# A change to a kernel

A Trainium2 kernel in raw Bass. Each change is traced through the code before it is run; then its result is given, and at the end why.

## The inputs

The reference program's inputs, by name, type and shape:

~~~text
x: float32 [64, 128, 256]
ctx_1024: float32 [64, 128, 256]
L0_attn_W_q: float32 [256, 256]
L0_attn_b_q: float32 [256]
L0_attn_W_k: float32 [256, 256]
L0_attn_b_k: float32 [256]
L0_attn_W_v: float32 [256, 256]
L0_attn_b_v: float32 [256]
L0_attn_W_o: float32 [256, 256]
L0_attn_b_o: float32 [256]
L0_attn_k_sample_idx: int32 [34]
L0_xattn_Wq: float32 [256, 256]
L0_xattn_Wk: float32 [256, 256]
L0_xattn_Wv: float32 [256, 256]
L0_ffn_gate_w: float32 [8, 256]
L0_ffn_gate_b: float32 [8]
L0_ffn_w1: float32 [8, 256, 256]
L0_ffn_b1: float32 [8, 256]
L0_ffn_w2: float32 [8, 256, 256]
L0_ffn_b2: float32 [8, 256]
L0_ffn_w3: float32 [8, 256, 256]
L0_ffn_b3: float32 [8, 256]
~~~

## The kernel

This version passes the check below. Parts that the changes do not touch are left out, as marked.

~~~python
import concourse.bass as bass
from concourse import mybir
from contextlib import ExitStack
B, L, D, H, U, NE = 64, 128, 256, 16, 34, 8
DH = D // H
NC = D // 128
HQ = 4
NQ = H // HQ
UM = U + 1
HS = 32
TS = 4
TR = TS * 128
# ... lines 13 to 22 left out
GONE = -3.0e38
def decoder_block(nc, x, ctx, wq, bq, wk, bk, wv, bv, wo, bo, sidx, xwqT, xwkT, xwvT,
# ... lines 25 to 28 left out
    ALU, ACT, AX = mybir.AluOpType, mybir.ActivationFunctionType, mybir.AxisListType.X
    st = ExitStack()
    with st:
# ... lines 32 to 35 left out
        bank = [st.enter_context(nc.psum_tensor(f"bank{i}", [128, 512], f32)) for i in range(8)]
# ... lines 37 to 39 left out
        m0, m1, m2 = bank[5], bank[6], bank[7]
        ident = sb("ident", [128, 128])
        hmask = sb("hmask", [128, HQ])
        iota8 = sb("iota8", [128, NE])
        kcol = sb("kcol", [128, 1])
        mean_w = sb("mean_w", [128, 128])
        epsc = sb("epsc", [128, 1])
        mhalf = sb("mhalf", [128, 1])
        wq_s, wo_s = sb("wq_s", [128, NC, D]), sb("wo_s", [128, NC, D])
        wkv_s = sb("wkv_s", [128, NC, 2 * D])
        xwq_s, xwk_s, xwv_s = (sb(n, [128, NC, D]) for n in ("xwq_s", "xwk_s", "xwv_s"))
# ... lines 51 to 53 left out
        samp = sb("samp", [128, UM])
# ... lines 55 to 64 left out
        xnT = sb("xnT", [128, NC, L])
        ktok = sb("ktok", [128, D])
        kT = sb("kT", [128, NC, L])
        qT = {"b": sb("qT", [128, 2, NC, L]), "d": sb("xqT", [128, 2, NC, L])}
        kbd = {"b": sb("kbd", [128, 2, NC, HQ, L]), "d": sb("xkbd", [128, 2, NC, HQ, L])}
        vh = {"b": sb("vh", [128, 2, H, HS]), "d": sb("xvh", [128, 2, H, HS])}
        mean_v = sb("mean_v", [128, 2, D])
        ksbd = sb("ksbd", [128, NC, HQ, UM])
        smax = sb("smax", [128, H])
        mtok = sb("mtok", [128, 2, H])
        mT = [sb("mT0", [32, L]), sb("mT1", [32, L])]
        top8 = sb("top8", [32, 8])
# ... lines 77 to 86 left out
        ctxT = sb("ctxT", [128, NC, L])
        xn2, xn2T = sb("xn2", [128, D]), sb("xn2T", [128, NC, L])
# ... lines 89 to 103 left out
        both = sb("both", [128, 2, NE], bf16)
        before = sb("before", [128, 2, NE], bf16)
# ... lines 106 to 131 left out
        S = {}
        def s(name):
            if name not in S:
                S[name] = sem(name)
            return S[name]
# ... lines 137 to 140 left out
        ANY = 1 << 20
        def is_int(v):
            return isinstance(v, int)
        def on(t):
            return not is_int(t) or 0 <= t < B
        def on2(j):
            return not is_int(j) or 0 <= j < B // 2
        def ge(eng, name, v, most=B):
            if is_int(v):
                v = min(v, most)
                if v <= 0:
                    return
            eng.wait_ge(s(name), v)
        def alone(eng):
            eng.sem_inc(s("passed"), 1)
# ... lines 156 to 190 left out
        def _(sp):
# ... lines 192 to 197 left out
            sp.dma_start(wkv_s[:, :, 0:D], wk.rearrange("(c p) n -> p c n", p=128)).then_inc(s("const_in"), 16)
            sp.dma_start(wkv_s[:, :, D:2 * D], wv.rearrange("(c p) n -> p c n", p=128)).then_inc(s("const_in"), 16)
            for dst, src in ((xwq_s, xwqT), (xwk_s, xwkT), (xwv_s, xwvT)):
                sp.dma_start(dst[:, :, :], src.rearrange("(c p) n -> p c n", p=128)).then_inc(s("const_in"), 16)
            with nc.allow_non_contiguous_dma(reason="small vectors, once"):
# ... lines 203 to 205 left out
                for dst, src, n in ((bk_s, bk, D), (bv_s, bv, D), (bo_s, bo, D), (idx_i, sidx, U)):
                    sp.dma_start(dst[:, :], src.rearrange("(a n) -> a n", a=1).to_broadcast([128, n])).then_inc(s("const_in"), 16)
# ... lines 208 to 229 left out
            def tile_in(i, q):
# ... lines 231 to 241 left out
                sp.dma_start(b3r[:, q, :], b3[bass.ds(e, 1), :].to_broadcast([128, D])).then_inc(s(f"tile_in{q}"), 16)
# ... lines 243 to 255 left out
        def _(pool):
            pool.memset(mean_w[:, :], 1.0 / L)
            pool.memset(epsc[:, :], EPS)
            pool.memset(mhalf[:, :], -0.5)
            for k in "bd":
                pool.memset(vh[k][:, :, :, :], 0.0).then_inc(s("zeroed"), 1)
            pool.wait_ge(s("zeroed"), 2)
            for k in "bd":
                pool.memset(vh[k][:, :, :, DH:DH + 1], 1.0).then_inc(s("ones_set"), 1)
# ... lines 265 to 267 left out
            pool.memset(padrow[:, :, 0:D], 0.0)
            pool.memset(padrow[:, :, D:RW], NOWHERE)
            pool.memset(top2[:, :], GONE).then_inc(s("pool_const"), 1)
# ... lines 271 to 276 left out
            def blocks(k, src, name, t, p):
                ge(pool, f"{name}_kT", t + 1)
                ge(pool, f"{k}_scores", 4 * t - 4, 4 * B)
                pool.tensor_tensor(kbd[k][:, p, :, :, :],
                                   src[:, :, :].unsqueeze(2).to_broadcast([128, NC, HQ, L]),
                                   hmask[:, :].unsqueeze(1).unsqueeze(3).to_broadcast([128, NC, HQ, L]),
                                   ALU.mult).then_inc(s(f"{k}_keys"), 1)
            pool.wait_ge(s("const_in"), 16 * CONST)
            def step(u, i, par):
                t, p = u - 3, parity(par, 3)
                if on(t):
# ... lines 288 to 292 left out
                    ge(pool, "k_sel", j + 1)
                    ge(pool, "a_mean", t + 1)
                    ge(pool, "c_context", t)
                    pool.tensor_tensor(umean[:, :].rearrange("p (h d) -> p h d", h=H),
                                       mean_v[:, p, :].rearrange("p (h d) -> p h d", h=H),
                                       nsel[:, p, :].unsqueeze(2).to_broadcast([128, H, DH]),
                                       ALU.mult).then_inc(s("c_umean"), 1)
                j = i - 4
                if par == 0 and on2(j):
# ... lines 302 to 304 left out
                    alone(pool)
# ... lines 306 to 321 left out
                if on(u - 1):
                    blocks("b", kT, "a", u - 1, parity(par, 1))
                if on(t):
                    blocks("d", xkT, "e", t, p)
                if par == 0 and on2(j):
                    ge(pool, "f_rows", j + 1)
                    ge(pool, "f_slot", j + 1)
                    alone(pool)
# ... lines 330 to 334 left out
            def tile_out(i, q):
                ge(pool, "y_ready", i * 2 + 2, ANY)
                ge(pool, "x_dest", i + 1, ANY)
                ge(pool, "y_out", i * (16 * TS), ANY)
                alone(pool)
# ... lines 340 to 345 left out
        def _(act):
            act.wait_ge(s("const_in"), 16 * CONST)
            act.wait_ge(s("pool_const"), 1)
            def exp(k, t, g):
                ge(act, f"{k}_shifted", 4 * t + g + 1, 4 * B)
                act.activation(pr[k][:, :, :], pr[k][:, :, :], ACT.Exp, scale=DH ** -0.5).then_inc(s(f"{k}_probs"), 1)
            def copy_T(k, t, g):
                ge(act, f"{k}_probsT", 4 * t + g + 1, 4 * B)
                ge(act, f"{k}_pv", 4 * t + g, 4 * B)
                act.activation(prT[k][:, :, :], ps_at[:, :].rearrange("p (j l) -> p j l", j=HQ), ACT.Copy)\
                    .then_inc(s(f"{k}_prT"), 1)
            def copy_o(k, t, name):
                ge(act, f"{k}_pv", 4 * t + 4, 4 * B)
                ge(act, f"{name}_oT_turned", t)
                act.activation(oT[k][:, :, :], ps_o[k][:, :].rearrange("p (g l) -> p g l", g=NQ), ACT.Copy)\
                    .then_inc(s(f"{k}_oT"), 1)
            def two(src):
                return src[:, 0:NC * L].rearrange("p (c l) -> p c l", c=NC)
            def step(u, i, par):
                q = quads(u)
                tA, pA, tC, pC, tG = u - 1, parity(par, 1), u - 3, parity(par, 3), u - 5
                j = i - 1
                topk = par == 1 and on2(j)
                jF = (i - 3) if par else (i - 4)
# ... lines 370 to 384 stand in the diff
                        ge(act, "a_transposed", tA + 1)
                        ge(act, "a_projected", tA)
                        act.activation(xnT[:, :, :], two(m0), ACT.Copy).then_inc(s("a_xnT"), 1)
                    if m == 2 and on(tC):
                        ge(act, "e_transposed", tC + 1)
                        ge(act, "e_projected", tC)
                        act.activation(cT[:, :, :], two(m2), ACT.Copy).then_inc(s("e_cT"), 1)
                    if m == 2 and on(tG):
                        copy_o("d", tG, "g")
                    if m == 3 and on(tA):
                        ge(act, "a_projected", tA + 1)
                        ge(act, "b_scores", 4 * tA - 4, 4 * B)
                        for c in range(NC):
# ... lines 398 to 411 stand in the diff
                        ge(act, "e_projected", tC + 1)
                        ge(act, "d_keys", tC)
                        act.activation(xkT[:, :, :], two(m2), ACT.Relu).then_inc(s("e_kT"), 1)
                        ge(act, "d_pv", 4 * tC - 4, 4 * B)
                        act.activation(vh["d"][:, pC, :, 0:DH], m2[:, 256:512].rearrange("p (h d) -> p h d", h=H),
                                       ACT.Relu).then_inc(s("d_values"), 1)
                    if m == 2 and par == 0 and on2(jF):
                        ge(act, "f_shifted", jF + 1)
                        act.activation(pe_[:, :, :], lg[:, :, :], ACT.Exp).then_inc(s("f_exp"), 1)
                    if m == 7 and par == 1 and on2(jF):
                        ge(act, "f_gated", jF + 1)
                        ge(act, "f_back", jF)
                        act.activation(lgT[:, :], m1[0:NE, 0:2 * L], ACT.Identity, bias=gb_s[:, 0:1]).then_inc(s("f_lgT"), 1)
                    if on(q[m - 1][1]):
                        copy_T(*q[m - 1])
                    if on(q[m][1]):
                        exp(*q[m])
                    if m == 7 and on(tC):
                        ge(act, "c_xn_turned", tC + 1)
                        ge(act, "c_queried", tC)
                        act.activation(xn2T[:, :, :], two(m1), ACT.Copy).then_inc(s("c_xnT"), 1)
# ... lines 433 to 438 stand in the diff
                    for c in range(NC):
                        ge(act, "x_turned", i * 2 + c + 1, ANY)
                        if c == 0:
                            ge(act, "h1_out", i * 2, ANY)
                        act.activation(x3T[c], bank[6 + c][:, :], ACT.Copy).then_inc(s("x_T"), 1)
                def first(i, q):
                    ge(act, "h1_out", i * 2 + 1, ANY)
                    ge(act, "h2_out", i * 2, ANY)
                    act.activation(h1[:, 0, :], bank[0][:, :], ACT.Relu, bias=wt[:, q, 3 * WL:3 * WL + 1]).then_inc(s("h1_0"), 1)
                if is_int(i) and i == 0:
# ... lines 449 to 451 left out
                more = not is_int(i) or i + 1 < NT
                if more:
                    turned(i + 1, (q + 1) % TB)
                ge(act, "h2_out", i * 2 + 1, ANY)
                ge(act, "h3_out", i * 2, ANY)
# ... lines 457 to 461 left out
            def group_out(g, q):
                ge(act, "added", g + 1, ANY)
# ... lines 464 to 468 left out
        def _(dve):
# ... lines 470 to 473 left out
            dve.tensor_scalar(idx_n[:, :], idx_f[:, :], 0.0, float(L), ALU.is_lt, ALU.mult).then_inc(s("idx"), 1)
# ... lines 475 to 477 left out
            dve.tensor_scalar(idx_n[:, :], idx_f[:, :], 0.0, float(L - 1), ALU.max, ALU.min).then_inc(s("idx"), 1)
            dve.wait_ge(s("idx"), 4)
            dve.tensor_scalar(samp[:, 0:U], idx_n[:, :], kcol[:, 0:1], None, ALU.is_equal).then_inc(s("idx"), 1)
            dve.wait_ge(s("idx"), 5)
            dve.reduce_sum(smax[:, 0:1], samp[:, 0:U], AX).then_inc(s("idx"), 1)
# ... lines 483 to 496 stand in the diff
                ge(dve, f"{name}_stats", t + 1)
                alone(dve)
                dve.bn_aggr(ag[:, :], stt[:, :]).then_inc(s(f"{name}_aggr"), 1)
            def tile(t):
                return xall[:, bass.ds(t, 1), :].rearrange("p b n -> p (b n)")
            def heads(ap):
                return ap.rearrange("p (h d) -> p h d", h=H)
            def step(u, i, par):
                q = quads(u)
                tA, pA, tC, pC, tG = u - 1, parity(par, 1), u - 3, parity(par, 3), u - 5
                j = i - 1
                topk = par == 1 and on2(j)
# ... lines 509 to 516 stand in the diff
                        dve.reduce_max(gm[:, :], L8, AX).then_inc(s("f_gm"), 1)
                        ge(dve, "f_gm", jF + 1)
                        dve.tensor_tensor(lg[:, :, :], L8, gm[:, :].unsqueeze(2).to_broadcast([128, 2, NE]), ALU.subtract)\
                            .then_inc(s("f_shifted"), 1)
                    if m == 2 and gate:
                        ge(dve, "f_exp", jF + 1)
                        dve.reduce_sum(gs[:, :], pe_[:, :, :], AX).then_inc(s("f_gsum"), 1)
# ... lines 524 to 526 left out
                        dve.tensor_tensor(probs[:, :, :], pe_[:, :, :], gr[:, :].unsqueeze(2).to_broadcast([128, 2, NE]),
                                          ALU.mult).then_inc(s("f_p"), 1)
                        ge(dve, "f_p", jF + 1)
                        dve.tensor_copy(weigh[:, bass.ds(jF * 2, 2), :], probs[:, :, 0:2]).then_inc(s("f_weigh"), 1)
                        alone(dve)
# ... lines 532 to 534 left out
                    if m == 3 and gate:
                        ge(dve, "f_top", jF + 1)
                        alone(dve)
# ... lines 538 to 543 left out
                        dve.tensor_tensor(oh[:, :, :, :].rearrange("p b k e -> p (b k) e"),
                                          iota8[:, :].unsqueeze(1).to_broadcast([128, 4, NE]),
                                          pf2[:, :, :].rearrange("p b k -> p (b k)").unsqueeze(2).to_broadcast([128, 4, NE]),
# ... lines 547 to 550 left out
                    if m == 6 and gate:
                        ge(dve, "f_pos", jF + 1)
                        dve.tensor_tensor(posE[:, :, :], m1[:, 0:2 * NE].rearrange("p (b e) -> p b e", b=2),
                                          row0[:, :].unsqueeze(1).to_broadcast([128, 2, NE]), ALU.add).then_inc(s("f_posE"), 1)
                        ge(dve, "f_posE", jF + 1)
                        for b in range(2):
                            last = dve.tensor_tensor(ohp[:, b, :, :], oh[:, b, :, :],
                                                     posE[:, b:b + 1, :].to_broadcast([128, 2, NE]), ALU.mult)
                        last.then_inc(s("f_ohp"), 1)
                        ge(dve, "f_ohp", jF + 1)
                        dve.reduce_sum(slot_f[:, :, :].rearrange("p b k -> p (b k)"),
                                       ohp[:, :, :, :].rearrange("p b k e -> p (b k) e"), AX).then_inc(s("f_slotf"), 1)
                        ge(dve, "f_slotf", jF + 1)
                        ge(dve, "dispatched", jF * 64, ANY)
                        dve.tensor_copy(slot[:, :, :], slot_f[:, :, :]).then_inc(s("f_slot"), 1)
                    if m == 7 and gate:
                        ge(dve, "f_norm", jF * 2 + 2)
                        ge(dve, "f_rstd", jF * 2 + 2)
                        for b in range(2):
                            for k in range(2):
                                dve.tensor_scalar(xrow[:, b, k, 0:D], tile(jF * 2 + b),
# ... lines 572 to 577 stand in the diff
                        dve.tensor_tensor(ktok[:, :], m0[:, 0:D], bk_s[:, :], ALU.add).then_inc(s("a_ktok"), 1)
                        ge(dve, "b_pv", 4 * tA - 4, 4 * B)
# ... lines 580 to 603 stand in the diff
                        ge(dve, "k_sel_turned", j + 1)
                        ge(dve, "c_umean", 2 * j)
                        dve.tensor_copy(sel[:, :, :], m2[:, 0:32].rearrange("p (b h) -> p b h", b=2)).then_inc(s("k_sel1"), 1)
                        dve.tensor_scalar(nsel[:, :, :], m2[:, 0:32].rearrange("p (b h) -> p b h", b=2), -1.0, 1.0,
                                          ALU.mult, ALU.add).then_inc(s("k_sel"), 1)
                    if m == (3 if par else 2) and on(tC):
                        jC = (i - 1) if par else (i - 2)
                        O = m1[:, :].rearrange("p (h e) -> p h e", h=H)
                        ge(dve, "c_oT_turned", tC + 1)
                        dve.reciprocal(rden[:, :], O[:, :, DH]).then_inc(s("c_rden"), 1)
                        ge(dve, "c_rden", tC + 1)
                        ge(dve, "k_sel", jC + 1)
                        dve.tensor_tensor(wsel[:, :], rden[:, :], sel[:, pC, :], ALU.mult).then_inc(s("c_wsel"), 1)
                        ge(dve, "c_wsel", tC + 1)
                        dve.tensor_tensor(heads(ctxa[:, :]), O[:, :, 0:DH],
                                          wsel[:, :].unsqueeze(2).to_broadcast([128, H, DH]), ALU.mult)\
                            .then_inc(s("c_scaled"), 1)
                        ge(dve, "c_scaled", tC + 1)
                        ge(dve, "c_umean", tC + 1)
                        ge(dve, "c_ctx_turned", tC)
                        dve.tensor_tensor(ctxv[:, :], ctxa[:, :], umean[:, :], ALU.add).then_inc(s("c_context"), 1)
                    if m == 3 and on(tG):
                        O = m2[:, :].rearrange("p (h e) -> p h e", h=H)
                        ge(dve, "g_oT_turned", tG + 1)
                        dve.reciprocal(xrden[:, :], O[:, :, DH]).then_inc(s("g_rden"), 1)
                        ge(dve, "g_rden", tG + 1)
                        dve.tensor_tensor(heads(xatt[:, :]), O[:, :, 0:DH],
                                          xrden[:, :].unsqueeze(2).to_broadcast([128, H, DH]), ALU.mult)\
# ... lines 632 to 637 stand in the diff
                        ge(dve, "f_veps", tG)
                        stats(tile(tG), stf, agf, "f", tG)
                    if m == 7 and on(tG):
                        ge(dve, "f_norm", tG + 1)
                        ge(dve, "f_rstd", tG + 1)
                        ge(dve, "f_turned", tG - 1)
                        dve.tensor_scalar(xn3[:, parity(par, 5), :], tile(tG), norm3[:, bass.ds(tG, 1), 0],
                                          norm3[:, bass.ds(tG, 1), 1], ALU.subtract, ALU.mult).then_inc(s("f_xn"), 1)
                    if m == 5 and on(tC):
                        ge(dve, "c_out", tC + 1)
                        ge(dve, "c_xb", tC + 1)
# ... lines 649 to 664 stand in the diff
                        ge(dve, "c_xn_turned", tC)
                        dve.tensor_scalar(xn2[:, :], tile(tC), agc[:, 0:1], rsc[:, 1:2], ALU.subtract, ALU.mult)\
                            .then_inc(s("c_xn"), 1)
                    if m == 5 and on(u):
                        ge(dve, f"x_in{par}", i * 16 + 16, 16 * B)
                        ge(dve, "l_rstd", u)
                        stats(tile(u), stl, agl, "l", u)
                    if m == 6 and on(u):
                        ge(dve, "l_rstd", u + 1)
                        ge(dve, "l_aggr", u + 1)
# ... lines 675 to 692 stand in the diff
                ins.then_inc(s("t_link"), 1)
                dve.wait_ge(s("t_link"), links[0])
            links = [0]
            dve.wait_ge(s("t_counted"), 1)
            link(dve.tensor_copy(cnt[:, :], m1[:, 0:NE]))
            link(dve.tensor_tensor(cmpS[:, :, :], cnt[:, :].unsqueeze(2).to_broadcast([128, NE, B * L // TR]),
                                   steps_c[:, :].unsqueeze(1).to_broadcast([128, NE, B * L // TR]), ALU.is_gt))
            link(dve.reduce_sum(nt[:, :], cmpS[:, :, :], AX))
            link(dve.tensor_tensor(ntm[:, :, :], upto[:, :, :], nt[:, :].unsqueeze(1).to_broadcast([128, NE, NE]), ALU.mult))
            link(dve.reduce_sum(cum[:, :], ntm[:, :, :], AX))
            link(dve.tensor_scalar(last1[:, :], cum[:, NE - 1:NE], -1.0, None, ALU.add))
            link(dve.tensor_scalar(ti[:, :], tile_c[:, :], last1[:, 0:1], None, ALU.min))
            link(dve.tensor_tensor(cmpT[:, :, :], ti[:, :].unsqueeze(2).to_broadcast([128, NT, NE]),
                                   cum[:, :].unsqueeze(1).to_broadcast([128, NT, NE]), ALU.is_ge))
            link(dve.reduce_sum(te[:, :], cmpT[:, :, :], AX))
            link(dve.tensor_tensor(cmpN[:, :, :], cmpT[:, :, :], nt[:, :].unsqueeze(1).to_broadcast([128, NT, NE]), ALU.mult))
            link(dve.reduce_sum(tn[:, :], cmpN[:, :, :], AX))
            link(dve.tensor_tensor(tn[:, :], ti[:, :], tn[:, :], ALU.subtract))
            link(dve.tensor_scalar(tn[:, :], tn[:, :], float(TR), None, ALU.mult))
            link(dve.tensor_scalar(trow[:, :], te[:, :], float(RC), None, ALU.mult))
# ... lines 713 to 717 left out
            def tile_of_expert(i, q):
                def first(i, q):
                    dve.wait_ge(s(f"tile_in{q}"), tiles_in(i, q))
                    ge(dve, "y_out", (i - TB + 1) * (16 * TS), ANY)
                    dve.tensor_copy(dest[:, q, :], xs[:, q, :, D]).then_inc(s("x_dest"), 1)
                    ge(dve, "h1_out", i * 2 + 2, ANY)
                    ge(dve, "h2_out", i * 2, ANY)
                    dve.tensor_scalar(h1[:, 1, :], bank[1][:, :], wt[:, q, 3 * WL + 1:3 * WL + 2], 0.0, ALU.add, ALU.max)\
                        .then_inc(s("h1_1"), 1)
                if is_int(i) and i == 0:
                    first(0, 0)
                ge(dve, "h2_out", i * 2 + 2, ANY)
                ge(dve, "h3_out", i * 2, ANY)
                dve.tensor_scalar(h2[:, 1, :], bank[3][:, :], wt[:, q, 3 * WL + NC + 1:3 * WL + NC + 2], 0.0, ALU.add, ALU.max)\
                    .then_inc(s("h2_1"), 1)
                if not is_int(i) or i + 1 < NT:
                    first(i + 1, (q + 1) % TB)
                for hf in range(2):
                    ge(dve, "h3_out", i * 2 + hf + 1, ANY)
                    ge(dve, "y_out", (i - TB + 1) * (16 * TS), ANY)
                    dve.tensor_tensor(y[q][:, 2 * hf:2 * hf + 2, :], bank[4 + hf][:, :].rearrange("p (t n) -> p t n", t=2),
                                      b3r[:, q:q + 1, :].to_broadcast([128, 2, D]), ALU.add).then_inc(s("y_ready"), 1)
            run_tiles(dve, tile_of_expert, 1)
            def add_results(g, q):
                dve.wait_ge(s(f"results_in{q}"), results(g, q))
                for k in range(2):
                    for t in range(GT):
                        a = tile(g * GT + t)
                        last = dve.scalar_tensor_tensor(a, yt[q][:, k, t, :], weigh[:, bass.ds(g * GT + t, 1), k], a,
                                                        ALU.mult, ALU.add)
                    if k == 0:
                        last.then_inc(s("added0"), 1)
                        ge(dve, "added0", g + 1, ANY)
# ... lines 751 to 753 left out
        def _(pe):
            mm = nc.tensor.matmul
            def scores(k, t, g, p):
                c, r = g // 2, g % 2
                rows = slice(64 * r, 64 * r + 64)
# ... lines 759 to 762 left out
                mm(ps_s[k][:, :], qT[k][rows, p, c, :], kbd[k][rows, p, c, :, :].rearrange("p j l -> p (j l)"),
                   start=True, stop=True).then_inc(s(f"{k}_scores"), 1)
            def turn_probs(k, t, g, u):
                ge(pe, f"{k}_probs", 4 * t + g + 1, 4 * B)
                if k == "b":
                    ge(pe, "d_prT", 4 * (u - 4) + g, 4 * B)
                    if is_int(t):
                        ge(pe, "b_prT", 4 * t + g, 4 * B)
                else:
                    ge(pe, "b_prT", 4 * (u - 2) + g + 1 if g < 3 else 4 * (u - 3) + 4, 4 * B)
                    if is_int(t):
                        ge(pe, "d_prT", 4 * t + g, 4 * B)
                for j in range(HQ):
                    last = nc.tensor.transpose(ps_at[:, j * L:(j + 1) * L], pr[k][:, j, :], ident[:, :])
                last.then_inc(s(f"{k}_probsT"), 1)
            def pv(k, t, g, p):
# ... lines 779 to 782 left out
                for j in range(HQ):
                    last = mm(ps_o[k][HS * j:HS * j + HS, g * L:(g + 1) * L], vh[k][:, p, HQ * g + j, :], prT[k][:, j, :],
                              start=True, stop=True, skip_group_check=True)
                last.then_inc(s(f"{k}_pv"), 1)
            def turn(dst, src, n=NC):
                for c in range(n):
                    last = nc.tensor.transpose(dst[:, c * L:(c + 1) * L], src[:, c * 128:(c + 1) * 128], ident[:, :])
                return last
            def rows_out(dst, w, src):
                for c in range(NC):
                    for k in range(NC):
                        last = mm(dst[:, c * L:(c + 1) * L], w[:, k, c * 128:(c + 1) * 128], src[:, k, :],
                                  start=(k == 0), stop=(k == NC - 1))
                return last
# ... lines 797 to 799 left out
            def step(u, i, par):
                q = quads(u)
                tA, pA, tC, pC, tG = u - 1, parity(par, 1), u - 3, parity(par, 3), u - 5
                j = i - 1
                topk = par == 1 and (not is_int(j) or 0 <= j < B // 2)
# ... lines 805 to 810 stand in the diff
                        if what == "s":
                            scores(k, t, g, p)
                        elif what == "t":
                            turn_probs(k, t, g, u)
                        else:
                            pv(k, t, g, p)
                    if m == 0 and on(tA):
                        ge(pe, "l_xn", tA + 1)
                        ge(pe, "a_m", 2 * tA, 2 * B)
# ... lines 820 to 826 stand in the diff
                        ge(pe, "d_queries", u - 3)
                        alone(pe)
# ... lines 829 to 838 stand in the diff
                        if par == 0 and on2(i - 4):
                            ge(pe, "f_shifted", i - 4 + 1)
                        turn(m1, oT["b"][:, :, :].rearrange("p g l -> p (g l)"), NQ).then_inc(s("c_oT_turned"), 1)
# ... lines 842 to 848 stand in the diff
                        turn(m2, cin[:, pC, :]).then_inc(s("e_transposed"), 1)
                    if m == 1 and on(tA):
                        ge(pe, "a_xnT", tA + 1)
                        for k in range(NC):
                            last = mm(m0[:, :], xnT[:, k, :], wkv_s[:, k, :], start=(k == 0), stop=(k == NC - 1))
                        last.then_inc(s("a_kv"), 1)
# ... lines 855 to 863 stand in the diff
                        alone(pe)
                        nc.tensor.transpose(m2[:, 0:32], selT[:, :], ident[0:32, 0:32]).then_inc(s("k_sel_turned"), 1)
# ... lines 866 to 871 stand in the diff
                        if topk:
                            ge(pe, "k_sel", j + 1)
# ... lines 874 to 886 stand in the diff
                        if topk:
                            ge(pe, "k_sel", j + 1)
                        rows_out(m2, xwk_s, cT)
# ... lines 890 to 901 stand in the diff
                        for k in range(NC):
                            last = mm(m1[0:NE, 0:2 * L], gw_s[:, k, :], x3p[:, k, :], start=(k == 0), stop=(k == NC - 1))
                        last.then_inc(s("f_gated"), 1)
                    if m == 6 and par == 0 and on2(i - 4):
                        ge(pe, "f_both", i - 4 + 1)
                        ge(pe, "f_before", i - 4 + 1)
                        ge(pe, "f_before0", i - 4 + 1)
                        ge(pe, "c_x1", tC + 1)
                        P8 = m1[:, 0:2 * NE]
                        mm(P8, ones[:, :], before[:, :, :].rearrange("p b e -> p (b e)"), start=True, stop=False)
# ... lines 912 to 939 stand in the diff
            pe.wait_ge(s("d_queries"), B)
            mm(m1[:, 0:NE], ones[:, :], chosen[:, :], start=True, stop=True).then_inc(s("t_counted"), 1)
            def weights(q, layer):
                return wt[:, q, layer * WL:(layer + 1) * WL].rearrange("p (k n) -> p k n", k=NC)
            def turn_rows(i, q):
                pe.wait_ge(s(f"tile_in{q}"), tiles_in(i, q))
                for c in range(NC):
                    ge(pe, "x_T", i * 2 + c - 1, ANY)
                    for sub in range(TS):
                        last = nc.tensor.transpose(bank[6 + c][:, sub * 128:(sub + 1) * 128],
                                                   xs[:, q, sub, c * 128:(c + 1) * 128], ident[:, :])
                    last.then_inc(s("x_turned"), 1)
            def layer1(i, q):
                ge(pe, "x_T", i * 2 + 2, ANY)
                for c in range(NC):
                    ge(pe, f"h1_{c}", i, ANY)
                    for k in range(NC):
                        last = mm(bank[c][:, :], weights(q, 0)[:, k, c * 128:(c + 1) * 128], x3T[k],
                                  start=(k == 0), stop=(k == NC - 1))
                    last.then_inc(s("h1_out"), 1)
            def tile(i, q):
                if is_int(i) and i == 0:
                    turn_rows(0, 0)
                    layer1(0, 0)
                more = not is_int(i) or i + 1 < NT
                if more:
                    turn_rows(i + 1, (q + 1) % TB)
                ge(pe, "h1_0", i + 1, ANY)
                ge(pe, "h1_1", i + 1, ANY)
                for c in range(NC):
                    ge(pe, f"h2_{c}", i, ANY)
                    for k in range(NC):
                        last = mm(bank[2 + c][:, :], weights(q, 1)[:, k, c * 128:(c + 1) * 128], h1[:, k, :],
# ... lines 973 to 976 left out
                ge(pe, "h2_0", i + 1, ANY)
                ge(pe, "h2_1", i + 1, ANY)
                for hf in range(2):
                    ge(pe, "y_ready", i * 2 + hf - 1, ANY)
                    for t in range(2):
                        for k in range(NC):
                            rows = slice((2 * hf + t) * 128, (2 * hf + t + 1) * 128)
                            last = mm(bank[4 + hf][:, t * D:(t + 1) * D], h2[:, k, rows], weights(q, 2)[:, k, :],
# ... lines 985 to 987 left out
_OUT = ((B, L, D), "float32")
def kernel(**inputs):
# ... lines 990 to 996 left out
    data = {"x": a["x"], "ctx": a["ctx_1024"], "wq": a[p + "W_q"], "bq": a[p + "b_q"], "wk": a[p + "W_k"],
# ... lines 998 to 1002 left out
            "experts": np.concatenate(
                [a[f + w].reshape(NE, NC, 128, D).transpose(0, 2, 1, 3).reshape(NE, 128, WL) for w in ("w1", "w2", "w3")]
# ... lines 1005 to 1026 left out
~~~

## The check

Each version is built for the chip and then run in the instruction-level simulator with its race detector on. The run must end, and the outputs must be finite and agree with the reference within bounds. A version can fail by a data race, a semaphore race, a deadlock, NaN or inf, wrong values, a read of memory that it has not written, or a refusal by the build. The simulator fills memory that was never written with NaN and refuses most reads of bytes that still belong to an earlier tile.

## Change 1, to the kernel above

~~~diff
--- before.py
+++ after.py
@@ -370,15 +370,9 @@
                 for m in range(8):
                     if m == 1 and on(u - 6):
                         ge(act, "f_turned", u - 5)
-                        if topk:
-                            ge(act, "k_turned", j + 1)
                         ge(act, "f_gated", (i - 3) if par else (i - 3), B // 2)
                         act.activation(x3p[:, :, par * L:(par + 1) * L], m2[:, 256:512].rearrange("p (c l) -> p c l", c=NC),
                                        ACT.Copy).then_inc(s("f_x3T"), 1)
-                    if m == 1 and topk:
-                        ge(act, "k_turned", j + 1)
-                        ge(act, "k_taken", j * 5)
-                        act.activation(mT[0][:, :], m2[0:32, 0:L], ACT.Copy).then_inc(s("k_mT"), 1)
                     if m == 1 and on(tC):
                         copy_o("b", tC, "c")
                     if m == 1 and on(tA):
@@ -398,14 +392,17 @@
                             last = act.activation(qT["b"][:, pA, c, :], m0[:, c * L:(c + 1) * L], ACT.Identity,
                                                   bias=bq_s[:, c:c + 1])
                         last.then_inc(s("b_queries"), 1)
-                        ge(act, "c_umean", tA - 1)
-                        act.activation(mean_v[:, pA, :], m0[:, 256:512], ACT.Copy).then_inc(s("a_mean"), 1)
                     if m == 5 and on(tC):
                         ge(act, "c_ctx_turned", tC + 1)
                         ge(act, "c_out", tC)
+                        ge(act, "a_averaged", tA + 1)
                         act.activation(ctxT[:, :, :], two(m1), ACT.Copy).then_inc(s("c_ctxT"), 1)
+                    if m == 5 and on(tA):
+                        ge(act, "a_averaged", tA + 1)
+                        ge(act, "c_umean", tA - 1)
+                        act.activation(mean_v[:, pA, :], m1[:, 256:512], ACT.Copy).then_inc(s("a_mean"), 1)
                     if m == 4 and on(tA):
-                        ge(act, "a_k_turned", tA + 1)
+                        ge(act, "a_sampled", tA + 1)
                         ge(act, "b_keys", tA)
                         act.activation(kT[:, :, :], two(m0), ACT.Copy).then_inc(s("a_kT"), 1)
                     if m == 6 and on(tC):
@@ -433,6 +430,10 @@
                         ge(act, "c_queried", tC + 1)
                         ge(act, "d_scores", 4 * tC - 4, 4 * B)
                         act.activation(qT["d"][:, pC, :, :], two(m1), ACT.Relu).then_inc(s("d_queries"), 1)
+                    if m == 7 and par == 0 and on2(j):
+                        ge(act, "k_turned", j + 1)
+                        ge(act, "k_taken", j * 5, 5 * B)
+                        act.activation(mT[0][:, :], m2[0:32, 0:L], ACT.Copy).then_inc(s("k_mT"), 1)
             run_bodies(act, step)
             def tile(i, q):
                 def turned(i, q):
@@ -483,14 +484,24 @@
             dve.wait_ge(s("idx"), 6)
             dve.tensor_scalar(samp[:, U:UM], smax[:, 0:1], 1.0 / U, None, ALU.mult)
             dve.tensor_copy(tri[:, :], tri_f[:, :]).then_inc(s("samp_ready"), 1)
-            def quad(k, t, g):
+            def quad(k, t, g, between):
                 S4 = ps_s[k][:, :].rearrange("p (j l) -> p j l", j=HQ)
                 ge(dve, f"{k}_scores", 4 * t + g + 1, 4 * B)
                 dve.reduce_max(mx[k][:, :], S4, AX).then_inc(s(f"{k}_max"), 1)
+                between()
                 ge(dve, f"{k}_max", 4 * t + g + 1, 4 * B)
                 ge(dve, f"{k}_probsT", 4 * t + g, 4 * B)
                 dve.tensor_tensor(pr[k][:, :, :], S4, mx[k][:, :].unsqueeze(2).to_broadcast([128, HQ, L]),
                                   ALU.subtract).then_inc(s(f"{k}_shifted"), 1)
+            def top_max(j, r):
+                ge(dve, "k_mT", j + 1)
+                ge(dve, "k_taken", j * 5 + r, ANY)
+                alone(dve)
+                dve.max(top8[:, :], mT[r % 2][:, :]).then_inc(s("k_max"), 1)
+            def top_taken(j, r):
+                ge(dve, "k_max", j * 5 + r + 1, ANY)
+                alone(dve)
+                dve.match_replace(mT[(r + 1) % 2][:, :], top8[:, :], mT[r % 2][:, :], GONE).then_inc(s("k_taken"), 1)
             def stats(src, stt, ag, name, t):
                 alone(dve)
                 dve.bn_stats(stt[:, :], src).then_inc(s(f"{name}_stats"), 1)
@@ -509,8 +520,17 @@
                 jF = i - 4
                 gate = par == 0 and on2(jF)
                 for m in range(8):
+                    def between():
+                        if topk and m == 0:
+                            top_max(j, 0)
+                        if topk and m == 1:
+                            top_taken(j, 1)
+                        if topk and m == 2:
+                            top_taken(j, 3)
                     if on(q[m][1]):
-                        quad(*q[m])
+                        quad(*q[m], between)
+                    else:
+                        between()
                     if m == 0 and gate:
                         L8 = m1[:, 0:2 * NE].rearrange("p (b e) -> p b e", b=2)
                         ge(dve, "f_back", jF + 1)
@@ -572,6 +592,11 @@
                                                   norm3[:, bass.ds(jF * 2 + b, 1), 0], norm3[:, bass.ds(jF * 2 + b, 1), 1],
                                                   ALU.subtract, ALU.mult)
                         dve.tensor_copy(xrow[:, :, :, D], token[:, bass.ds(jF * 2, 2), :]).then_inc(s("f_rows"), 1)
+                    if m == 0 and topk:
+                        top_taken(j, 0)
+                        top_max(j, 1)
+                    if m == 1 and topk:
+                        top_max(j, 2)
                     if m == 1 and on(tA):
                         ge(dve, "a_kv", tA + 1)
                         ge(dve, "a_sampled", tA)
@@ -580,24 +605,16 @@
                         dve.tensor_tensor(vh["b"][:, pA, :, 0:DH], heads(m0[:, D:2 * D]), heads(bv_s[:, :]), ALU.add)\
                             .then_inc(s("b_values"), 1)
                     if m == 1 and topk:
-                        ge(dve, "k_mT", j + 1)
-                        for r in range(U // 8):
-                            alone(dve)
-                            dve.max(top8[:, :], mT[r % 2][:, :]).then_inc(s("k_max"), 1)
-                            ge(dve, "k_max", j * 5 + r + 1, 1 << 20)
-                            alone(dve)
-                            dve.match_replace(mT[(r + 1) % 2][:, :], top8[:, :], mT[r % 2][:, :], GONE)\
-                                .then_inc(s("k_taken"), 1)
-                            ge(dve, "k_taken", j * 5 + r + 1, 1 << 20)
+                        top_taken(j, 2)
+                        top_max(j, 3)
                     if m == 2 and topk:
-                        alone(dve)
-                        dve.max(top8[:, :], mT[0][:, :]).then_inc(s("k_max"), 1)
-                        ge(dve, "k_max", j * 5 + 5, 1 << 20)
+                        top_max(j, 4)
+                        ge(dve, "k_max", j * 5 + 5, ANY)
                         dve.tensor_copy(top2[:, 0:U % 8], top8[:, 0:U % 8]).then_inc(s("k_top2"), 1)
                         ge(dve, "k_top2", j + 1)
                         alone(dve)
                         dve.match_replace(mT[1][:, :], top2[:, :], mT[0][:, :], GONE).then_inc(s("k_taken"), 1)
-                        ge(dve, "k_taken", j * 5 + 5, 1 << 20)
+                        ge(dve, "k_taken", j * 5 + 5, ANY)
                         ge(dve, "k_sel_turned", j)
                         dve.tensor_scalar(selT[:, :], mT[1][:, :], GONE, None, ALU.is_equal).then_inc(s("k_selT"), 1)
                     if m == 3 and topk:
@@ -632,6 +649,14 @@
                             .then_inc(s("g_scaled"), 1)
                         ge(dve, "g_scaled", tG + 1)
                         dve.tensor_tensor(tile(tG), xatt[:, :], tile(tG), ALU.add).then_inc(s("g_x2"), 1)
+                    if m == 4 and on(tA):
+                        ge(dve, "a_sampled", tA + 1)
+                        ge(dve, "a_scored", 2 * tA, 2 * B)
+                        dve.tensor_tensor(ksbd[:, :, :, :],
+                                          m0[:, 256:256 + NC * UM].rearrange("p (c u) -> p c u", c=NC).unsqueeze(2)
+                                          .to_broadcast([128, NC, HQ, UM]),
+                                          hmask[:, :].unsqueeze(1).unsqueeze(3).to_broadcast([128, NC, HQ, UM]),
+                                          ALU.mult).then_inc(s("a_ksbd"), 1)
                     if m == 4 and on(tG):
                         ge(dve, "g_x2", tG + 1)
                         ge(dve, "f_norm", tG)
@@ -649,16 +674,6 @@
                         dve.tensor_tensor(tile(tC), m1[:, 0:D], tile(tC), ALU.add).then_inc(s("c_x1"), 1)
                         ge(dve, "c_x1", tC + 1)
                         stats(tile(tC), stc, agc, "c", tC)
-                    if m == 5 and on(tA):
-                        ge(dve, "a_sampled", tA + 1)
-                        if is_int(tA) and tA == 0:
-                            pass
-                        ge(dve, "a_scored", tA)
-                        dve.tensor_tensor(ksbd[:, :, :, :],
-                                          m0[:, 0:NC * UM].rearrange("p (c u) -> p c u", c=NC).unsqueeze(2)
-                                          .to_broadcast([128, NC, HQ, UM]),
-                                          hmask[:, :].unsqueeze(1).unsqueeze(3).to_broadcast([128, NC, HQ, UM]),
-                                          ALU.mult).then_inc(s("a_ksbd"), 1)
                     if m == 6 and on(tC):
                         ge(dve, "c_rstd", tC + 1)
                         ge(dve, "c_aggr", tC + 1)
@@ -675,18 +690,17 @@
                         ge(dve, "a_transposed", u - 1)
                         dve.tensor_scalar(xn[:, par, :], tile(u), agl[:, 0:1], rsl[:, 1:2], ALU.subtract, ALU.mult)\
                             .then_inc(s("l_xn"), 1)
-                    if m == 7 and on(tA):
-                        ge(dve, "a_scored", tA + 1)
+                    if m in (5, 6) and on(tA):
+                        r = m - 5
+                        ge(dve, "a_scored", 2 * tA + r + 1, 2 * B)
                         W4 = smax[:, :].rearrange("p (c r j) -> p c r j", c=NC, r=2)
                         V4 = mtok[:, pA, :].rearrange("p (c r j) -> p c r j", c=NC, r=2)
-                        SS = [mm[:, 0:NC * HQ * UM].rearrange("p (c j u) -> p c j u", c=NC, j=HQ) for mm in (m0, m2)]
-                        for r in range(2):
-                            dve.reduce_max(W4[:, :, r, :], SS[r][:, :, :, 0:U], AX).then_inc(s("a_smax"), 1)
-                        ge(dve, "a_smax", tA * 2 + 2, 2 * B)
-                        ge(dve, "k_turned", (i - 1) if par else (i - 1), B // 2)
-                        for r in range(2):
-                            last = dve.tensor_tensor(V4[:, :, r, :], W4[:, :, r, :], SS[r][:, :, :, U], ALU.subtract)
-                            last.then_inc(s("a_m"), 1)
+                        SS = m0[:, 0:NC * HQ * UM].rearrange("p (c j u) -> p c j u", c=NC, j=HQ)
+                        dve.reduce_max(W4[:, :, r, :], SS[:, :, :, 0:U], AX).then_inc(s("a_smax"), 1)
+                        ge(dve, "a_smax", tA * 2 + r + 1, 2 * B)
+                        ge(dve, "k_turned", i if par else i - 1, B // 2)
+                        dve.tensor_tensor(V4[:, :, r, :], W4[:, :, r, :], SS[:, :, :, U], ALU.subtract)\
+                            .then_inc(s("a_m"), 1)
             run_bodies(dve, step)
             def link(ins):
                 links[0] += 1
@@ -805,6 +819,13 @@
                 for m in range(8):
                     for back, what in ((0, "s"), (1, "t"), (2, "v")):
                         k, t, g = q[m - back]
+                        if what == "v" and m == 7 and on(tC):
+                            ge(pe, "c_xn", tC + 1)
+                            if par == 1 and on2(i - 3):
+                                ge(pe, "f_lgT", i - 3 + 1)
+                            if par == 0 and on2(i - 4):
+                                ge(pe, "f_posE", i - 4 + 1)
+                            turn(m1, xn2).then_inc(s("c_xn_turned"), 1)
                         if not on(t):
                             continue
                         p = par if m - back >= 0 else 1 - par
@@ -820,7 +841,11 @@
                         turn(m0, xn[:, pA, :]).then_inc(s("a_transposed"), 1)
                     if m == 0 and on(u - 6):
                         ge(pe, "f_xn", u - 5)
-                        ge(pe, "a_m", 2 * (u - 1), 2 * B)
+                        ge(pe, "e_kT", tC)
+                        ge(pe, "d_values", tC)
+                        ge(pe, "g_scaled", tG)
+                        if topk:
+                            ge(pe, "k_mT", j + 1)
                         turn(m2[:, 256:512], xn3[:, par, :]).then_inc(s("f_turned"), 1)
                     if m == 0 and par == 0 and on2(i - 4):
                         ge(pe, "f_lgT", i - 4 + 1)
@@ -829,10 +854,6 @@
                         for b in range(2):
                             last = nc.tensor.transpose(m1[:, b * NE:(b + 1) * NE], lgT[:, b * L:(b + 1) * L], ident[0:NE, 0:NE])
                         last.then_inc(s("f_back"), 1)
-                    if m == 0 and topk:
-                        ge(pe, "a_m", j * 4 + 4, 2 * B)
-                        nc.tensor.transpose(m2[0:32, 0:L], mtok[:, :, :].rearrange("p b h -> p (b h)"), ident[:, :])\
-                            .then_inc(s("k_turned"), 1)
                     if m == 1 and on(tC):
                         ge(pe, "b_oT", tC + 1)
                         ge(pe, "d_queries", tC)
@@ -842,7 +863,8 @@
                     if m == 1 and on(tC):
                         jC = (i - 1) if par else (i - 2)
                         ge(pe, f"ctx_in{pC}", jC * 16 + 16, 16 * B)
-                        ge(pe, "a_m", 2 * (u - 1), 2 * B)
+                        ge(pe, "e_kT", tC)
+                        ge(pe, "d_values", tC)
                         ge(pe, "f_x3T", u - 5)
                         if topk:
                             ge(pe, "k_mT", j + 1)
@@ -855,9 +877,7 @@
                     if m == 2 and on(tA):
                         ge(pe, "a_ktok", tA + 1)
                         ge(pe, "b_values", tA + 1)
-                        rows_out(m0, wq_s, xnT)
-                        mm(m0[:, 256:512].rearrange("p (h d) -> p h d", h=H), mean_w[:, :], vh["b"][:, pA, :, 0:DH],
-                           start=True, stop=True).then_inc(s("a_projected"), 1)
+                        rows_out(m0, wq_s, xnT).then_inc(s("a_projected"), 1)
                     if m == 3 and topk:
                         ge(pe, "k_selT", j + 1)
                         ge(pe, "e_cT", tC + 1)
@@ -866,6 +886,11 @@
                     if m == 4 and on(tC):
                         ge(pe, "c_context", tC + 1)
                         turn(m1, ctxv).then_inc(s("c_ctx_turned"), 1)
+                    if m == 4 and on(tA):
+                        ge(pe, "a_mean", tA)
+                        ge(pe, "b_values", tA + 1)
+                        mm(m1[:, 256:512].rearrange("p (h d) -> p h d", h=H), mean_w[:, :], vh["b"][:, pA, :, 0:DH],
+                           start=True, stop=True).then_inc(s("a_averaged"), 1)
                     if m == 3 and on(tG):
                         ge(pe, "d_oT", tG + 1)
                         ge(pe, "e_cT", tC + 1)
@@ -874,13 +899,11 @@
                         turn(m2, oT["d"][:, :, :].rearrange("p g l -> p (g l)"), NQ).then_inc(s("g_oT_turned"), 1)
                     if m == 3 and on(tA):
                         ge(pe, "b_queries", tA + 1)
-                        ge(pe, "a_mean", tA + 1)
-                        turn(m0, ktok).then_inc(s("a_k_turned"), 1)
-                    if m == 5 and on(tC):
-                        ge(pe, "c_ctxT", tC + 1)
-                        for k in range(NC):
-                            last = mm(m1[:, 0:D], ctxT[:, k, :], wo_s[:, k, :], start=(k == 0), stop=(k == NC - 1))
-                        last.then_inc(s("c_out"), 1)
+                        turn(m0, ktok)
+                        for c in range(NC):
+                            last = mm(m0[:, 256 + c * UM:256 + (c + 1) * UM], ktok[:, c * 128:(c + 1) * 128], samp[:, :],
+                                      start=True, stop=True)
+                        last.then_inc(s("a_sampled"), 1)
                     if m == 5 and on(tC):
                         ge(pe, "g_scaled", tG + 1)
                         ge(pe, "e_cT", tC + 1)
@@ -890,12 +913,24 @@
                         for k in range(NC):
                             last = mm(m2[:, 256:512], cT[:, k, :], xwv_s[:, k, :], start=(k == 0), stop=(k == NC - 1))
                         last.then_inc(s("e_projected"), 1)
-                    if m == 5 and on(tA):
-                        ge(pe, "a_kT", tA + 1)
+                    if m == 5 and on(tC):
+                        ge(pe, "c_ctxT", tC + 1)
+                        ge(pe, "a_mean", tA + 1)
+                        for k in range(NC):
+                            last = mm(m1[:, 0:D], ctxT[:, k, :], wo_s[:, k, :], start=(k == 0), stop=(k == NC - 1))
+                        last.then_inc(s("c_out"), 1)
+                    if m in (5, 6) and on(tA):
+                        r = m - 5
+                        if r == 0:
+                            ge(pe, "a_kT", tA + 1)
+                            ge(pe, "a_ksbd", tA + 1)
+                        else:
+                            ge(pe, "a_m", 2 * tA + 1, 2 * B)
+                        rows = slice(64 * r, 64 * r + 64)
                         for c in range(NC):
-                            last = mm(m0[:, c * UM:(c + 1) * UM], ktok[:, c * 128:(c + 1) * 128], samp[:, :],
-                                      start=True, stop=True)
-                        last.then_inc(s("a_sampled"), 1)
+                            last = mm(m0[:, c * HQ * UM:(c + 1) * HQ * UM], qT["b"][rows, pA, c, :],
+                                      ksbd[rows, c, :, :].rearrange("p j u -> p (j u)"), start=True, stop=True)
+                        last.then_inc(s("a_scored"), 1)
                     if m == 6 and par == 1 and on2(i - 3):
                         ge(pe, "f_x3T", i * 2 - 4)
                         ge(pe, "c_x1", tC + 1)
@@ -912,28 +947,15 @@
                         mm(P8, tri[:, :], both[:, :, :].rearrange("p b e -> p (b e)"), start=False, stop=True)\
                             .then_inc(s("f_pos"), 1)
                     if m == 7 and on(tC):
-                        ge(pe, "c_xn", tC + 1)
-                        if par == 1 and on2(i - 3):
-                            ge(pe, "f_lgT", i - 3 + 1)
-                        if par == 0 and on2(i - 4):
-                            ge(pe, "f_posE", i - 4 + 1)
-                        turn(m1, xn2).then_inc(s("c_xn_turned"), 1)
-                    if m == 7 and on(tA):
-                        ge(pe, "a_ksbd", tA + 1)
+                        ge(pe, "c_xnT", tC + 1)
+                        rows_out(m1, xwq_s, xn2T).then_inc(s("c_queried"), 1)
+                    if m == 7 and par == 0 and on2(j):
+                        ge(pe, "a_m", j * 4 + 4, 2 * B)
                         ge(pe, "e_kT", tC + 1)
                         ge(pe, "d_values", tC + 1)
                         ge(pe, "g_scaled", tG + 1)
-                        if topk:
-                            ge(pe, "k_sel", j + 1)
-                        for c in range(NC):
-                            for r in range(2):
-                                rows = slice(64 * r, 64 * r + 64)
-                                last = mm((m0, m2)[r][:, c * HQ * UM:(c + 1) * HQ * UM], qT["b"][rows, pA, c, :],
-                                          ksbd[rows, c, :, :].rearrange("p j u -> p (j u)"), start=True, stop=True)
-                        last.then_inc(s("a_scored"), 1)
-                    if m == 7 and on(tC):
-                        ge(pe, "c_xnT", tC + 1)
-                        rows_out(m1, xwq_s, xn2T).then_inc(s("c_queried"), 1)
+                        nc.tensor.transpose(m2[0:32, 0:L], mtok[:, :, :].rearrange("p b h -> p (b h)"), ident[:, :])\
+                            .then_inc(s("k_turned"), 1)
             run_bodies(pe, step)
             pe.wait_ge(s("f_chosen"), B // 2)
             pe.wait_ge(s("f_posE"), B // 2)
~~~

### Trace

1. Hunks in order.
- ACT m=1: drops a `k_turned` wait before the x3p copy, and the `mT[0]` copy.
- ACT m=3 to 5: `mean_v` copy moves from m0 to m1[256:512] behind `a_averaged`; `kT` copy waits `a_sampled`.
- ACT m=7, par 0: new place of the `mT[0]` copy.
- DVE: `quad` gains `between`; new `top_max` and `top_taken`; the top-k rounds spread over m=0..2.
- DVE m=4: `ksbd` from m0[256:326]. DVE m=5,6: `smax`/`mtok`, one r per m, all in m0.
- PE: `turn(m1, xn2)` goes ahead of pv at m=7; m2 waits change; averaging goes to m1 at m=4; sampling goes to m0 at m=3; `c_out` moves after `e_projected`; scoring runs at m=5,6 in m0; `k_turned` moves to m=7 of par 0.

2. Top-k counts, pair j=0. m=0: `top_max(0)` makes k_max 1. `top_taken(0)` waits 1, writes mT[1], and makes k_taken 1. `top_max(1)` waits k_taken 1 and reads mT[1]. m=1: taken(1) writes mT[0] (k_taken 2), max(2) waits 2, taken(2) writes mT[1] (3), max(3) waits 3. m=2: taken(3) waits k_max 4 and writes mT[0] (4), then max(4) waits 4 and reads mT[0]. The final replace writes mT[1] (5). `top8` is rewritten only behind a k_taken that covers its reader. For j=31 the final wait is 160, passed with `ANY`. `between` is called within the same m, so the late-bound name `m` is right, and the `else: between()` arm covers a quad that is off. Closed.

3. Does `k_turned` see a finished pair? At par 0, u=2i, tA=2i-1 and j=i-1, so the pair is tiles 2i-2 and 2i-1. `a_m` rises twice per tile, so `j * 4 + 4` = 4i is met by m=6 of this same u. For u=2: tile 0 gives a_m 2, tile 1 gives 4, and the wait is 4. The next writer of `mtok` is at par 1 with `ge(dve, "k_turned", i if par else i - 1, ...)`: at u=3, i=1, wait 1. At u=1, i=0, no wait is needed. At u=65, tA=64 is off. Closed.

4. `mT[0]` is written by ACT at par 0 m=7 behind `k_taken` 5j, and read at par 1 behind `k_mT` j+1. m2 as source: PE's next writes at par 1 are `f_turned`, with `k_mT` j+1 if topk, and the cin turn with the same wait. At u=3, where `f_turned` is off, the cin turn alone carries it. That also stands in for the dropped ACT wait on k_turned: k_turned is now complete before f_turned is issued. Closed.

5. m2 before `k_turned`: at m=5 it got xkT and v; `e_kT` and `d_values` tC+1 come first. `g_scaled` covers the O read. For u=2 all three have no earlier tile and m2 is fresh. The dropped `a_m` waits at f_turned and cin protected scoring results that lived in m2. Those are now in m0. `e_kT`/`d_values` tC cover the former step's readers, and `g_scaled` was waited in the former step's m=5. Closed.

6. m0 chain for tile tA. `turn(m0, xn)` waits `a_m` 2tA. kv is read by DVE, then `a_ktok` and `b_values` precede queries. Queries are read by ACT, then `b_queries` precedes `turn(m0, ktok)` and sampling. Sampling ends at column 256+70=326, inside 512. Its `start=True` clears bits, not the transposed data, as the Trainium skill's PSUM page states. `last` signals both, since matmuls complete in order. Scoring r=0 waits `a_kT` and `a_ksbd`; it writes 280 columns over both. r=1 overwrites the same 280 columns only behind `a_m` 2tA+1, which follows both the reduce and the subtract of r=0. No write meets a reader.

7. Reads against reads in m0 at m=4: ACT copies `two(m0)` after `a_sampled`, while DVE reads m0[:, 256:326] after the same `a_sampled`. Nothing orders the two. The Trainium skill's PSUM page says two engines on one bank and quadrant collide, reads against reads included. So this is a real hazard on silicon. The bytes are disjoint and neither writes m0, so an access-ordering detector has no conflicting pair here; whether the simulator's bank check counts two readers is not shown. This stays open as the main risk.

8. m1 at m=4: `turn(m1, ctxv)` waits `c_context`, whose chain follows the last O read. The averaging matmul then writes m1[256:512]. ACT's `ctxT` copy waits both `c_ctx_turned` and `a_averaged`, so PE does not write during that read. The `mean_v` copy follows on ACT. `c_out` waits `c_ctxT` and `a_mean` tA+1. At u=1,2, with tC off, averaging waits `a_mean` tA. At u=3 `turn(m1, oT)` waits `b_oT`, made by ACT after the u=2 mean copy on a strict FIFO. At u=65,66 the counts clip to 64, already reached. Closed.

9. `mean_v[:, pA]` is rewritten behind `c_umean` tA-1, meaning tile tA-2 was consumed. `vh["b"]` is rewritten behind `b_pv` 4tA-4, and PE issues that tile's averaging before that pv. `ktok` is rewritten behind `a_sampled`. `ksbd` waits `a_scored` 2tA, matching two increments per tile. `smax` counts 2tA+r+1. All values agree with 2B limits.

10. Deadlock at m=7: PE issues t of q[6], then waits `c_xn`, then issues v of q[5]. `c_xn` comes from DVE m=6, whose quad needs only PE's m=6 work. `f_posE` is also DVE m=6 from `f_pos` at PE m=6. `f_lgT` is issued on ACT before `copy_T(q[6])`, so a `*_pv` wait in that copy does not block it. The rstd producer lies in omitted lines; the printed lines give no cycle.

11. Deadlock at m=5,6: PE r=0 needs ACT m=4 and DVE m=4, both behind PE m=3. DVE's r=0 comes after `c_out`, which PE issues before scoring. PE m=6 then waits DVE m=5. ACT's ctxT needs PE m=4 only. ACT's `k_mT` follows `c_queried`, which PE issues before `k_turned`. No cycle.

12. Operands: `ksbd` and `mtok` take one PSUM input each, beside `hmask` and `smax` in SBUF. The averaging output starts at byte 1024 of m1 and ends at 2048, one bank. Scoring uses 64-row tiles at 0 and 64; the two are separated by `a_m`, so different row tiles never share the bank at once. Legal.

13. Weighing: counts, slots and bank hand-overs close. The riskiest new access is the scoring of r=1 over r=0 in m0, closed by `ge(pe, "a_m", 2 * tA + 1, 2 * B)`. The unordered ACT and DVE reads of m0 at m=4 remain a possible bank-conflict report, less likely than a clean run. The forecast is a pass.

Verdict before the run: it passes the check (chance of passing: 73 in 100).

### Result

The version failed with a data race.

~~~text
PsumBankConflict: PSUM bank conflict (core 0): Activation READ(bank5) and the earlier DVE READ(bank5) both use PSUM bank 5, partitions 0-31, and nothing orders them: the earlier instruction is DVE instruction #14 and engine Activation is only synchronized with DVE instructions through #13.
Prior Instruction I-2773 : DVE TensorTensor wait:S[a_sampled]>=1 out=[dt.float32@ksbd_set:[[280, 128], [1, 280]]] in=[dt.float32@bank5_set+256:[[512, 128], [35, 2], [0, 4], [1, 35]], dt.float32@hmask_set:[[4, 128], [0, 2], [1, 4], [0, 35]]] op=AluOpType.mult  update:S[a_ksbd]++1
Current Instruction I-1468 : ACT Activation wait:S[a_sampled]>=1 out=[dt.float32@kT_set:[[256, 128], [1, 256]]] in=[dt.float32@bank5_set:[[512, 128], [1, 256]], 0, 1, 0] func=ActivationFunctionType.Copy  update:S[a_kT]++1
~~~

## Trying a fix

Step 7 already found this: the bank5 readers are m0's `kT` copy on ACT (I-1468) and the `ksbd` multiply on DVE (I-2773, #14), both released by `a_sampled`>=1. One must wait for the other; DVE waiting for `a_kT` orders them without adding an ACT wait.

~~~diff
--- before.py
+++ after.py
@@ -653,4 +653,5 @@
                         ge(dve, "a_sampled", tA + 1)
                         ge(dve, "a_scored", 2 * tA, 2 * B)
+                        ge(dve, "a_kT", tA + 1)
                         dve.tensor_tensor(ksbd[:, :, :, :],
                                           m0[:, 256:256 + NC * UM].rearrange("p (c u) -> p c u", c=NC).unsqueeze(2)
~~~

`a_kT` rises once per tile, so `tA + 1` means this tile's ACT read of m0 has ended before DVE reads. That ACT copy needs PE's m=3 work and older `b_keys`, none of it behind DVE's m=4 multiply, so no cycle shows. The next `a_kT` increment follows `a_ksbd` through PE, so the count is safe. Other hand-overs of m0, m1 and m2 pass through PE; a second fault in left-out lines remains the main risk. Chance of passing: 86 in 100.

The patched version passed the check.

The pass confirms that making DVE wait for this tile's `a_kT` satisfies the check; the patched version was not run on a chip. It cures the fault: the two bank reads can no longer overlap. Given up is the freedom of DVE's `ksbd` multiply, and of the DVE work queued behind it, to run before or beside ACT's `kT` copy. PE's own `a_kT` wait at m=5 is now implied by `a_ksbd`. The printed code shows no second place to mend.

## Why change 1 failed

The rule is in the Trainium skill's PSUM page: different engines must be kept apart by bank and quadrant, reads against reads included. Disjoint columns do not help.

In the kernel before the change, ACT copied `kT` behind `a_k_turned`, and PE sampled only after `a_kT`, so DVE's read behind `a_sampled` came later. On trn2 the page measures an error status and mostly wrong read data when such reads overlap, so a chip is exposed to harm; this pair was not run there.

The trace in hindsight. Step 7 found the exact pair, said "Nothing orders the two", and cited the deciding rule. It then discounted it because "an access-ordering detector has no conflicting pair here". That was assumed. The check as printed does not name bank conflicts, but the page includes reads against reads, and the message shows that the detector counts them. Step 13 repeated the error by ranking the pair below a clean run and naming r=1 scoring as the riskiest access.

Step 6's "No write meets a reader" is right but asks too little of PSUM. Step 12 says different row tiles "never share the bank at once". Within one r all the matmuls use the same rows, and r=1 waits `a_m`, so that holds. Step 8 has the same kind of hazard in view, but both m1 copies are on ACT, so no second engine reads there.

To carry over. Any two accesses by different engines to one PSUM bank and quadrant need an order between them; disjoint columns do not make them safe, nor does it help that both only read. When a change packs two results into one bank and signals both with one semaphore, check whether two engines read them behind that same wait.
